# A change to a kernel

A Trainium2 kernel in raw Bass. Each change is traced through the code before it is run; then its result is given, and at the end why.

## The inputs

From the reference program:

~~~python
kernel_name = 'mk_decoder_postln_d1_seqx_r8_78e86b'
~~~

The reference program's inputs, by name, type and shape:

~~~text
x: float32 [16, 56, 256]
ctx_2048: float32 [16, 1500, 256]
mask_BxSxS2_ff0: float32 [16, 56, 1500]
L0_attn_Wq: float32 [256, 256]
L0_attn_bq: float32 [256]
L0_attn_Wk: float32 [256, 256]
L0_attn_bk: float32 [256]
L0_attn_Wv: float32 [256, 256]
L0_attn_bv: float32 [256]
L0_attn_Wo: float32 [256, 256]
L0_attn_bo: float32 [256]
L0_xattn_wq: float32 [256, 256]
L0_xattn_bq: float32 [256]
L0_xattn_wk: float32 [256, 256]
L0_xattn_bk: float32 [256]
L0_xattn_wv: float32 [256, 256]
L0_xattn_bv: float32 [256]
L0_xattn_wo: float32 [256, 256]
L0_xattn_bo: float32 [256]
L0_ffn_gate_w: float32 [8, 256]
L0_ffn_W: float32 [256, 256]
L0_ffn_atoms: float32 [64, 2048]
L0_ffn_expert_atom_weights: float32 [8, 64]
L0_ffn_importance: float32 [8, 2048]
L0_ffn_mask_idx: int32 [2048]
~~~

## The kernel

This version passes the check below. Parts that the changes do not touch are left out, as marked.

~~~python
import concourse.bass as bass
from concourse import mybir
from contextlib import ExitStack
F32 = mybir.dt.float32
F32R = mybir.dt.float32r
BF16 = mybir.dt.bfloat16
I32 = mybir.dt.int32
U32 = mybir.dt.uint32
ALU = mybir.AluOpType
ACT = mybir.ActivationFunctionType
AX = mybir.AxisListType
B, S, D = 16, 56, 256
# ... lines 13 to 16 left out
T = B * S
TT = 2 * S
NT = T // TT
HALF = T // 2
HT = HALF // TT
# ... lines 22 to 30 left out
E, A_ATOMS, NS = 8, 64, 2048
# ... lines 32 to 42 left out
def self_attention_phase(nc, io, keep):
    ctx = ExitStack()
    with ctx:
        sb = lambda n, s, d=F32: ctx.enter_context(nc.sbuf_tensor(n, s, d))
        sem = lambda n: ctx.enter_context(nc.semaphore(n))
# ... lines 48 to 52 left out
        x_sb = sb("x_sb", [TT, NT, D])
# ... lines 54 to 65 left out
        def tokens_in(buf):
            return buf[0:TT].rearrange("p u n c -> p (u n c)")[:, 0:NT * D].rearrange("p (i d) -> p i d", i=NT)
        resid = tokens_in(relu_neg)
        stats = sb("stats", [TT, NT, 6])
        mv = sb("mv", [TT, NT, 2])
        var_eps = sb("var_eps", [TT, NT])
        minus_half = sb("minus_half", [TT, NT])
        rstd = sb("rstd", [TT, NT])
# ... lines 74 to 81 left out
        x_scale = sb("x_scale", [TT, NT])
        x_inv = sb("x_inv", [TT, NT])
        x_tmp = tokens_in(phi)
        x_int = split(w_raw[0:TT].rearrange("p n k d -> p (n k d)")[:, NT * D:NT * D + NT * D // 2].bitcast(BF16), NT)
# ... lines 86 to 88 left out
        query = resid
        q_scaled = split(w_raw[0:TT].rearrange("p n k d -> p (n k d)")[:, 0:NT * D], NT)
# ... lines 91 to 124 left out
        rstd_ready = sem("rstd_ready")
# ... lines 126 to 145 left out
        def batches(h):
            return slice(h * B // 2, (h + 1) * B // 2)
# ... lines 148 to 151 left out
        def row(ap, n):
            return ap.unsqueeze(0).broadcast_to([n, D])
        with nc.Block() as block:
            @block.sync
            def _(sp):
# ... lines 157 to 162 left out
                for h in range(2):
                    for m in range(KT):
                        bs = slice(h * B // 2, (h + 1) * B // 2)
# ... lines 166 to 170 left out
            def _(pool):
# ... lines 172 to 191 left out
                for h in range(2):
                    g = slice(h * HT, (h + 1) * HT)
                    pool.wait_ge(var_ready, h + 1)
                    nc.gpsimd.tensor_tensor(rstd[:, g], var_eps[:, g], minus_half[:, g], ALU.pow).then_inc(rstd_ready, 1)
                pool.wait_ge(rstd_ready, 2)
                for i in range(HT + 1, NT):
                    nc.gpsimd.tensor_scalar(keep["x1"][:, i], resid[:, i], mv[:, i, 0:1], rstd[:, i:i + 1],
                                            ALU.subtract, ALU.mult).then_inc(x1_pool, 1)
# ... lines 200 to 294 left out
            def _(act):
# ... lines 296 to 304 left out
                nc.scalar.activation(neg_bias[:], qkv_bias[:], ACT.Copy, scale=-1.0).then_inc(identb_ready, 1)
# ... lines 306 to 319 left out
                for u in range(4):
                    h, e = divmod(u, KT)
                    for n in range(2):
                        act.wait_ge(qkv_in_psum, 3 * u + n + 1)
                        src = ps[:, 3 * (u % 2) + n, 0:HALF]
                        nc.scalar.activation(relu_neg[:, u, n], src, ACT.Relu, scale=-1.0,
                                             bias=neg_bias[:, n, e:e + 1]).then_inc(relus, 1)
                        nc.scalar.activation(relu_pos[:, u, n], src, ACT.Relu,
                                             bias=qkv_bias[:, n, e:e + 1]).then_inc(relus, 1)
                    act.wait_ge(relus, 4 * u + 4)
                    nc.scalar.activation(relu_neg[:, u], relu_neg[:, u], ACT.Exp, scale=-1.0).then_inc(exps, 1)
# ... lines 331 to 338 left out
                nc.scalar.activation(wq_scale_row[:], ps[0:TT, 7, 0:D], ACT.Copy, scale=SCALE).then_inc(row_ready, 1)
                act.wait_ge(mask_ready, 1)
                for n in range(4):
                    m, h = n % 2, n // 2
                    act.wait_ge(qT_in_psum, n + 1)
                    for e in range(2):
                        nc.scalar.activation(qbd_hi[:, m, batches(h), e], qT(m, h), ACT.Identity, scale=head_mask[:, e:e + 1]).then_inc(qbd_hi_ready, 1)
            @block.vector
            def _(dve):
# ... lines 348 to 359 left out
                nc.vector.tensor_scalar(wq_scale[:], wq_scale[:], 1.0 / QMAX, QEPS, ALU.mult, ALU.max).then_inc(wq_steps, 1)
# ... lines 361 to 363 left out
                for e in range(KT):
                    nc.vector.tensor_scalar(diag[:, e], keep["ident"][:], wq_scale[:, e:e + 1], None, ALU.mult).then_inc(diag_ready, 1)
                dve.wait_ge(wq_steps, 3)
                for e in range(KT):
                    nc.vector.tensor_scalar(wq_tmp[:, e], w_raw[:, XQ, e], wq_inv[:, e:e + 1], ROUND, ALU.mult, ALU.add).then_inc(wq_steps, 1)
                dve.wait_ge(wq_steps, 5)
                nc.vector.tensor_scalar(wq_tmp[:], wq_tmp[:], ROUND, QMAX, ALU.subtract, ALU.min).then_inc(wq_steps, 1)
# ... lines 371 to 376 left out
                nc.vector.tensor_tensor(x_sb[:], x_sb[:], bo_row[:].unsqueeze(1).broadcast_to([TT, NT, D]), ALU.add).then_inc(xbo_ready, 1)
                nc.vector.tensor_scalar(xbq_row[:], xbq_row[:], SCALE, None, ALU.mult).then_inc(xbo_ready, 1)
                def weight_lo(k):
# ... lines 380 to 382 left out
                    nc.vector.tensor_tensor(lo[:], split(ps[:, 6 + k % 2], KT), hi[:].bitcast(F32), ALU.subtract).then_inc(wT_lo, 1)
                for u in range(4):
# ... lines 385 to 389 left out
                    nc.vector.scalar_tensor_tensor(out=kv[:, u], in0=ps[:, 3 * (u % 2) + 2, 0:HALF], scalar=qkv_bias[:, 2, e:e + 1],
                                                   in1=phi[:, u, 0], op0=ALU.add, op1=ALU.mult).then_inc(v_used, 1)
                    dve.wait_ge(v_used, u + 1)
                    nc.vector.tensor_tensor_scan(kv_sum[:, u], keep_going[:], kv[:, u], 0.0, ALU.mult, ALU.add).then_inc(scanned, 1)
                    dve.wait_ge(scanned, u + 1)
                    nc.vector.scalar_tensor_tensor(out=context[:, e, h * HALF:(h + 1) * HALF], in0=kv_sum[:, u], scalar=SCALE,
                                                   in1=phi[:, u, 1], op0=ALU.mult, op1=ALU.mult).then_inc(context_ready, 1)
# ... lines 397 to 401 left out
                for h in range(2):
                    for i in range(h * HT, (h + 1) * HT):
                        if i % 2 == 0:
                            dve.wait_ge(attn_in_psum, i // 2 + 1)
                        nc.vector.tensor_tensor(resid[:, i], ps[0:TT, i // 2, (i % 2) * D:(i % 2 + 1) * D], x_sb[:, i], ALU.add).then_inc(resid_ready, 1)
                    for i in range(h * HT, (h + 1) * HT):
                        dve.wait_ge(resid_ready, i + 1)
                        nc.vector.bn_stats(stats[:, i], resid[:, i]).then_inc(stats_ready, 1)
                    for i in range(h * HT, (h + 1) * HT):
                        dve.wait_ge(stats_ready, i + 1)
                        nc.vector.bn_aggr(mv[:, i], stats[:, i]).then_inc(mv_ready, 1)
                    g = slice(h * HT, (h + 1) * HT)
                    dve.wait_ge(mv_ready, (h + 1) * HT)
                    nc.vector.tensor_scalar(var_eps[:, g], mv[:, g, 1], LN_EPS, None, ALU.add).then_inc(var_ready, 1)
                def scaled_query(i):
                    if i % 2 == 0:
                        dve.wait_ge(q_in_psum, i // 2 + 1)
                    nc.vector.scalar_tensor_tensor(out=q_scaled[:, i], in0=ps[0:TT, i // 2, (i % 2) * D:(i % 2 + 1) * D],
                                                   scalar=x_scale[:, i:i + 1], in1=wq_scale_row[:], op0=ALU.mult, op1=ALU.mult).then_inc(q_scaled_ready, 1)
                def biased_query(h):
                    g = slice(h * HT, (h + 1) * HT)
                    dve.wait_ge(q_scaled_ready, (h + 1) * HT)
                    nc.vector.tensor_tensor(query[:, g], q_scaled[:, g], xbq_row[:].unsqueeze(1).broadcast_to([TT, HT, D]), ALU.add).then_inc(query_ready, HT)
                for i in range(HT + 1):
                    if i % HT == 0:
                        dve.wait_ge(rstd_ready, i // HT + 1)
                    nc.vector.tensor_scalar(keep["x1"][:, i], resid[:, i], mv[:, i, 0:1], rstd[:, i:i + 1],
                                            ALU.subtract, ALU.mult).then_inc(x1_ready, 1)
                for h in range(2):
                    g = slice(h * HT, (h + 1) * HT)
# ... lines 432 to 434 left out
                    nc.vector.tensor_reduce(x_scale[:, g], keep["x1"][:, g], AX.X, ALU.max, apply_absolute_value=True).then_inc(x_steps, 1)
                    dve.wait_ge(x_steps, 4 * h + 1)
                    nc.vector.tensor_scalar(x_scale[:, g], x_scale[:, g], 1.0 / QMAX, QEPS, ALU.mult, ALU.max).then_inc(x_steps, 1)
# ... lines 438 to 440 left out
                    for i in range(h * HT, (h + 1) * HT):
                        ins = nc.vector.tensor_scalar(x_tmp[:, i], keep["x1"][:, i], x_inv[:, i:i + 1], ROUND, ALU.mult, ALU.add)
                    ins.then_inc(x_steps, 1)
                    dve.wait_ge(x_steps, 4 * h + 4)
                    for i in range(h * HT, (h + 1) * HT):
                        nc.vector.tensor_scalar(x_int[:, i], x_tmp[:, i], ROUND, QMAX, ALU.subtract, ALU.min).then_inc(x_int_ready, 1)
# ... lines 447 to 456 left out
                for i in range(HT, NT):
                    scaled_query(i)
                biased_query(1)
                for n in range(4):
                    m, h = n % 2, n // 2
                    dve.wait_ge(qbd_hi_ready, 2 * n + 2)
                    for e in range(2):
                        nc.vector.scalar_tensor_tensor(out=qbd_lo[:, m, batches(h), e], in0=qT(m, h), scalar=head_mask[:, e:e + 1],
                                                       in1=qbd_hi[:, m, batches(h), e].bitcast(F32), op0=ALU.mult, op1=ALU.subtract).then_inc(qbd_lo_ready, 1)
# ... lines 466 to 489 left out
NST = NS // P
# ... lines 491 to 505 left out
def expert_room(keep):
# ... lines 507 to 509 left out
    def take(which, cols, rows=P, dt=None):
        view = room[which][0:rows, at[which]:at[which] + cols]
        at[which] += cols
        return view.bitcast(dt) if dt else view
    return {
        "pick_r": split(take("room", NST * D), NST),
        "c_stack": take("room", HALF),
        "xg": [take("room", HALF, dt=F32) for j in range(XG_ROOM)] + [take("v", HALF) for j in range(XG_ROOM, NST - 1)]
# ... lines 518 to 523 left out
        "col_i": take("context", NST, dt=I32),
        "idx_col": take("context", NST, dt=I32),
        "row_i": take("context", NST, dt=I32),
        "row_f": take("context", NST),
# ... lines 528 to 530 left out
def half_of(h):
    return slice(h * HALF, (h + 1) * HALF)
# ... lines 533 to 546 left out
def gather_on_gpsimd(nc, pool, io, keep, h, j):
    e = expert_room(keep)
    nc.gpsimd.indirect_dma_start(e["xg"][j], None, io["x2T"][h], bass.IndirectOffsetOnAxis(ap=e["col_i"][:, j:j + 1], axis=0)
# ... lines 550 to 556 left out
def result_on_gpsimd(nc, pool, keep, tile):
    pool.wait_ge(keep["var_ready"], tile + 1)
    t = slice(tile, tile + 1)
    nc.gpsimd.tensor_tensor(keep["rstd"][:, t], keep["var_eps"][:, t], keep["minus_half"][:, t], ALU.pow).then_inc(keep["rstd_ready"], 1)
# ... lines 561 to 580 left out
def late_unit_on_tensor(nc, keep, u, h, bank):
    kind, p, q = u
    tiles = range(h * HT, (h + 1) * HT)
# ... lines 584 to 601 left out
    elif kind == "T":
        for j, i in enumerate(tiles):
            last = nc.tensor.transpose(bank[:, j * TT:(j + 1) * TT], keep["x1"][:, i, p * P:(p + 1) * P], keep["ident"][0:TT, 0:TT])
# ... lines 605 to 626 left out
def late_unit_on_vector(nc, dve, keep, u, h, bank, tile, in_psum, in_value, out, out_value, read=True, chain=True):
    kind, p, q = u
    done = tile * R_STEPS
    steps = keep["r_steps"]
# ... lines 631 to 635 left out
    if u == ("R", 0, 0):
        nc.vector.reciprocal(k["rsum"][:], k["sums"][:, bass.ds(2 * tile, 2)]).then_inc(steps, 1)
        dve.wait_ge(steps, done + 1)
        nc.vector.tensor_tensor(k["r_norm"][:], bank[0:PN].rearrange("p (k d) -> p k d", d=PD),
                                k["rsum"][:].rearrange("p b k -> p (b k)").unsqueeze(2).broadcast_to([PN, 2 * NP, PD]),
                                ALU.mult).then_inc(out, 1)
    elif u == ("R", 1, 0):
# ... lines 643 to 649 left out
        nc.vector.tensor_scalar(k["r_scale"][:], k["r_scale"][:], 1.0 / QMAX, QEPS, ALU.mult, ALU.max).then_inc(steps, 1)
# ... lines 651 to 653 left out
        nc.vector.tensor_scalar(k["r_tmp"][:], k["r_sb"][:], k["r_inv"][:, 0:1], ROUND, ALU.mult, ALU.add).then_inc(steps, 1)
        dve.wait_ge(steps, done + 5)
        nc.vector.tensor_scalar(k["r_int"][:], k["r_tmp"][:], ROUND, QMAX, ALU.subtract, ALU.min).then_inc(k["r_int_ready"], 1)
    elif u == ("R", 2, 0):
        nc.vector.tensor_scalar(k["r_intT"][:], split(bank.bitcast(BF16)[:, 0:KT * TT], KT), -QMAX, None, ALU.max).then_inc(out, 1)
    elif u == ("R", 3, 0):
        if read:
            nc.vector.scalar_tensor_tensor(out=k["r_tmp"][:], in0=bank[0:TT, 0:D], scalar=k["r_scale"][:, 0:1],
                                           in1=k["wo_scale_row"][:], op0=ALU.mult, op1=ALU.mult).then_inc(out, 1)
        if not chain:
            return
        dve.wait_ge(out, out_value)
        nc.vector.tensor_tensor(k["resid"][:], k["r_tmp"][:], k["x1"][:, tile], ALU.add).then_inc(steps, 1)
        dve.wait_ge(steps, done + 6)
        nc.vector.bn_stats(k["stats"][:], k["resid"][:]).then_inc(steps, 1)
        dve.wait_ge(steps, done + 7)
        nc.vector.memset(k["r_cell"][:], 0.0).then_inc(steps, 1)
        nc.vector.bn_aggr(k["mv"][:], k["stats"][:]).then_inc(steps, 1)
        dve.wait_ge(steps, done + 9)
        nc.vector.tensor_scalar(k["var_eps"][:, bass.ds(tile, 1)], k["mv"][:, 1:2], LN_EPS, None, ALU.add).then_inc(k["var_ready"], 1)
    elif kind == "T":
        dve.wait_ge(k["x2T_hi_ready"], KT * h + p + 1)
        hi, lo = x2T_parts(keep, h)
        nc.vector.tensor_tensor(lo[:, p], bank[:, 0:HALF], hi[:, p].bitcast(F32), ALU.subtract).then_inc(out, 1)
    elif u == ("L", 0, 0):
        nc.vector.tensor_copy(k["logitsT"][:], bank[0:E, 0:HALF]).then_inc(out, 1)
    elif u == ("L", 1, 0):
        nc.vector.tensor_scalar(k["logits"][:], bank[0:TT, 0:HT * E].rearrange("p (i e) -> p i e", e=E), CLIP, -CLIP, ALU.min, ALU.max).then_inc(out, 1)
        dve.wait_ge(out, out_value)
        route_on_vector(nc, dve, keep, h)
    else:
        dve.wait_ge(k["c_hi_ready"], h + 1)
        nc.vector.tensor_tensor(expert_room(k)["c_lo"][:, half_of(h)], bank[0:E, 0:HALF], shares_stack(k, h)[0:E].bitcast(F32), ALU.subtract).then_inc(out, 1)
def route_on_vector(nc, dve, keep, h):
    k, steps, first = keep, keep["route_steps"], h * ROUTE_STEPS
    for i in range(HT):
        nc.vector.max(k["top"][:, i], k["logits"][:, i]).then_inc(steps, 1)
    dve.wait_ge(steps, first + HT)
    nc.vector.tensor_tensor(k["gap"][:], k["top"][:, :, 1], k["top"][:, :, 0], ALU.subtract).then_inc(steps, 1)
    for i in range(HT):
        nc.vector.max_index(k["top_i"][:, i], k["top"][:, i], k["logits"][:, i]).then_inc(steps, 1)
    dve.wait_ge(steps, first + 2 * HT + 1)
    nc.vector.tensor_copy(k["top_f"][:], k["top_i"][:]).then_inc(steps, 1)
def shares_on_vector(nc, dve, keep, h):
    k, steps, first = keep, keep["route_steps"], h * ROUTE_STEPS + 2 * HT + 2
    route, hit, hit_w = k["route"], k["hit"], k["hit_w"]
    dve.wait_ge(k["egap_ready"], h + 1)
    nc.vector.tensor_scalar(k["den"][:], k["egap"][:], 1.0, None, ALU.add).then_inc(steps, 1)
    dve.wait_ge(steps, first + 1)
    nc.vector.reciprocal(route[:, 0], k["den"][:]).then_inc(steps, 1)
    dve.wait_ge(steps, first + 2)
    nc.vector.tensor_tensor(route[:, 1], k["egap"][:], route[:, 0], ALU.mult).then_inc(steps, 1)
    dve.wait_ge(k["channels"], 2)
    for n in range(2):
        nc.vector.tensor_tensor(hit[:, n], expert_room(k)["expert_row"].unsqueeze(1).broadcast_to([TT, HT, E]),
                                k["top_f"][:, :, n:n + 1].broadcast_to([TT, HT, E]), ALU.is_equal).then_inc(steps, 1)
    dve.wait_ge(steps, first + 5)
    for n in range(2):
        nc.vector.tensor_tensor(hit_w[:, n], hit[:, n], route[:, n].unsqueeze(2).broadcast_to([TT, HT, E]), ALU.mult).then_inc(steps, 1)
    dve.wait_ge(steps, first + 7)
# ... lines 714 to 721 stand in the diff
        sb = lambda n, s, d=F32: ctx.enter_context(nc.sbuf_tensor(n, s, d))
        sem = lambda n: ctx.enter_context(nc.semaphore(n))
        v_sb = keep["v_sb"]
        cT_hi, cT_lo, k_hi, k_lo, context = projection_room(keep)
        k_stack = keep["k_stack"]
        q_stack = sb("q_stack", [STACK * PD, 2, NP, PN], F32R)
        mask_sb = sb("mask_sb", [PN, 2, L])
        scores = sb("scores", [PN, 2, L])
        shift = sb("shift", [PN, 2])
        wait_cell = sb("wait_cell", [PN, 1])
        probsT = sb("probsT", [LT, 2, NL, PN])
        x1 = keep["x1"]
        room = v_sb[:, 1].rearrange("p l d -> p (l d)")
        wo_raw, w_raw, wo_tmp = (split(room[:, n * KT * D:(n + 1) * KT * D], KT) for n in range(3))
        diag = split(room[:, 3 * KT * D:3 * KT * D + KT * P], KT)
        wo_int = split(room[:, 4 * KT * D:4 * KT * D + KT * D // 2].bitcast(BF16), KT)
        ones = room[:, 5 * KT * D:5 * KT * D + TT]
        bo_row = room[0:TT, 5 * KT * D + TT:5 * KT * D + TT + D]
        importance = sb("importance", [P, E * NS // P])
        gate = probsT[0:E].rearrange("p h j n -> p (h j n)")[:, 0:NS]
        atoms = scores[0:A_ATOMS].rearrange("p h l -> p (h l)")[:, 0:NS]
        w8_lo = k_stack[0:E, NP - 2:NP].rearrange("p k l -> p (k l)")[:, 0:NS]
        wo_scale = sb("wo_scale", [P, KT])
        wo_inv = sb("wo_inv", [P, KT])
        gate_raw = sb("gate_raw", [E, D])
        atom_w = sb("atom_w", [E, A_ATOMS])
        atom_shift = sb("atom_shift", [E, 1])
        atom_sum = sb("atom_sum", [E, 1])
        atom_rsum = sb("atom_rsum", [E, 1])
        atom_p = sb("atom_p", [E, A_ATOMS])
        atom_pn = sb("atom_pn", [E, A_ATOMS])
        atom_pT = sb("atom_pT", [A_ATOMS, E])
        ps_scores = ctx.enter_context(nc.psum_tensor("ps_scores", [P, NC, 512], F32))
        ps_T = ctx.enter_context(nc.psum_tensor("ps_T", [P, 2, 512], F32))
        ps_proj = ctx.enter_context(nc.psum_tensor("ps_proj", [P, 2, 512], F32))
        psb_proj, psb_scores = ps_proj[:, :, :].bitcast(BF16), ps_scores[:, :, :].bitcast(BF16)
        ps_out = ctx.enter_context(nc.psum_tensor("ps_out", [P, 512], F32))
        ctx_in = keep["ctx_in"]
        mask_in = [sem(f"mask_in{a}") for a in range(2)]
        q_in = [sem(f"q_in{a}") for a in range(2)]
        k_in = [sem(f"k_in{p}") for p in range(NP)]
        unit_in_psum = sem("unit_in_psum")
        hi_ready = sem("hi_ready")
        unit_out = sem("unit_out")
        scores_in_psum = sem("scores_in_psum")
        scores_ready = sem("scores_ready")
        wait_taken = sem("wait_taken")
        probs_ready = sem("probs_ready")
        probsT_in_psum = sem("probsT_in_psum")
# ... lines 771 to 795 left out
        with nc.Block() as block:
            @block.sync
            def _(sp):
# ... lines 799 to 806 left out
                def load_weights():
                    rows = lambda w: w.rearrange("(k p) d -> p k d", p=P)
                    row = lambda v: v.unsqueeze(0).broadcast_to([TT, D])
# ... lines 810 to 819 left out
                def stack_k(m):
                    for k in range(GP):
                        rows = slice(k * PD, (k + 1) * PD)
# ... lines 823 to 871 left out
            def _(pool):
                pool.wait_ge(load["bo"], 16)
                nc.gpsimd.tensor_tensor(x1[:], x1[:], bo_row.unsqueeze(1).broadcast_to([TT, NT, D]), ALU.add).then_inc(x1_bo_ready, 1)
                nc.gpsimd.memset(keep["minus_half"][:], -0.5).then_inc(keep["half_set"], 1)
                pool.wait_ge(keep["half_set"], 1)
                for i in range(NT - 2):
# ... lines 878 to 880 left out
                result_on_gpsimd(nc, pool, keep, NT - 2)
# ... lines 882 to 885 left out
                for j in range(NST):
# ... lines 887 to 891 left out
                    if j == NST - 1:
# ... lines 893 to 895 left out
            def _(pe):
                def terms(w_hi, w_lo, x_hi, x_lo):
                    return ((w_hi, x_hi), (w_hi, x_lo), (w_lo, x_hi))
                def unit(first, at, n, u, a):
# ... lines 900 to 920 left out
                    elif kind == "K":
                        pe.wait_ge(unit_out, first + at[("X", q, 1)] + 1 + 2)
                        c, e = slice(q * LC, (q + 1) * LC), slice(p * P, (p + 1) * P)
# ... lines 924 to 927 left out
                    else:
                        pe.wait_ge(unit_out, first + at[("X", (2 * p + 1) // TC, 1)] + 1 + 2)
                        for j in range(2):
                            c = slice((2 * p + j) * LT, (2 * p + j + 1) * LT)
# ... lines 932 to 1035 left out
            def _(act):
                def unit_hi(first, at, n, u):
# ... lines 1038 to 1046 left out
                    else:
# ... lines 1048 to 1053 left out
                        nc.scalar.activation(k_hi[:, q * LC:(q + 1) * LC], src, ACT.Identity,
                                             bias=keep["xbk"][:, p:p + 1]).then_inc(hi_ready, 1)
                def exponentials(b, t):
                    act.wait_ge(scores_ready, b * NP + t + 1)
                    nc.scalar.activation(scores[:, t % 2], scores[:, t % 2], ACT.Exp, scale=-1.0, bias=shift[:, t % 2:t % 2 + 1],
# ... lines 1059 to 1092 left out
                def prepare(n):
                    if n == 1:
# ... lines 1095 to 1099 left out
                        nc.scalar.activation(atom_p[:], atom_w[:], ACT.Exp, bias=atom_shift[:, 0:1], accum_out=atom_sum[:, 0:1]).then_inc(atom_exp, 1)
                        act.wait_ge(load["imp"], 16)
                        nc.scalar.activation(importance[:], importance[:], ACT.Exp, scale=-1.0).then_inc(gate_exp, 1)
# ... lines 1103 to 1126 left out
            def _(dve):
                def unit_rest(first, at, n, u, a, out=True, chain=True):
# ... lines 1129 to 1141 left out
                    if kind == "X":
                        c = slice(p * LC, (p + 1) * LC)
                        nc.vector.tensor_tensor(cT_lo[:, q, c], ps_proj[:, bank, 0:LC], cT_hi[:, q, c].bitcast(F32),
                                                ALU.subtract).then_inc(unit_out, 1)
                    else:
                        c = slice(q * LC, (q + 1) * LC)
                        nc.vector.scalar_tensor_tensor(out=k_lo[:, c], in0=ps_proj[:, bank, 0:LC], scalar=keep["xbk"][:, p:p + 1],
                                                       in1=k_hi[:, c].bitcast(F32), op0=ALU.add, op1=ALU.subtract).then_inc(unit_out, 1)
                def masked_scores(b, half, a, t, before):
# ... lines 1151 to 1158 left out
                    nc.vector.tensor_tensor_reduce(out=split(scores[:, t % 2], NC), in0=ps_scores[0:PN, :, 0:LC],
                                                   in1=split(mask_sb[:, a], NC), scale=-1.0, scalar=BIG, op0=ALU.add, op1=ALU.min,
# ... lines 1161 to 1192 left out
                def prepare(n):
                    if n == 1:
# ... lines 1195 to 1200 left out
                        nc.vector.tensor_scalar(wo_scale[:], wo_scale[:], 1.0 / QMAX, QEPS, ALU.mult, ALU.max).then_inc(wo_steps, 1)
                        dve.wait_ge(wo_steps, 2)
                        nc.vector.reciprocal(wo_inv[:], wo_scale[:]).then_inc(wo_steps, 1)
                        for e in range(KT):
                            nc.vector.tensor_scalar(diag[:, e], keep["ident"][:], wo_scale[:, e:e + 1], None, ALU.mult).then_inc(diag_ready, 1)
                        dve.wait_ge(wo_steps, 3)
                        for e in range(KT):
                            nc.vector.tensor_scalar(wo_tmp[:, e], wo_raw[:, e], wo_inv[:, e:e + 1], ROUND, ALU.mult, ALU.add).then_inc(wo_steps, 1)
                        dve.wait_ge(wo_steps, 5)
                        nc.vector.tensor_scalar(wo_tmp, wo_tmp, ROUND, QMAX, ALU.subtract, ALU.min).then_inc(wo_steps, 1)
# ... lines 1211 to 1213 left out
                        nc.vector.tensor_tensor(keep["wT_lo"][:], split(ps_scores[:, 0], KT), keep["wT_hi"][:].bitcast(F32), ALU.subtract).then_inc(wT_lo_ready, 1)
                        dve.wait_ge(prepared_out, GATE_T)
                        nc.vector.tensor_tensor(keep["gateT_lo"][:], split(ps_out[:, 0:KT * E], KT), keep["gateT_hi"][:].bitcast(F32), ALU.subtract).then_inc(wT_lo_ready, 1)
                    if n == 2:
# ... lines 1218 to 1220 left out
                        nc.vector.tensor_scalar(atom_pn[:], atom_p[:], atom_rsum[:, 0:1], None, ALU.mult).then_inc(atom_steps, 1)
# ... lines 1222 to 1225 left out
                    if n == 5:
# ... lines 1227 to 1229 left out
                        nc.vector.tensor_tensor(g, ps_scores[0:E, 0:NC], g, ALU.mult).then_inc(gate_steps, 1)
                        g = gate[:, NC * 512:NS]
                        nc.vector.tensor_tensor(g, ps_T[0:E, 0], g, ALU.mult).then_inc(gate_steps, 1)
                    if n == 6:
                        dve.wait_ge(w8_hi_ready, 1)
                        nc.vector.tensor_tensor(w8_lo, gate, keep["w_stack"][0:E].bitcast(F32), ALU.subtract).then_inc(w8_lo_ready, 1)
# ... lines 1236 to 1253 left out
                def beside(t):
# ... lines 1255 to 1257 left out
                    for j in range(NST * t // NP, NST * (t + 1) // NP):
# ... lines 1259 to 1262 left out
def kept(nc, ctx):
    sb = lambda n, s, d=F32: ctx.enter_context(nc.sbuf_tensor(n, s, d))
    return {
# ... lines 1266 to 1268 left out
        "x1": sb("x1", [TT, NT, D]),
        "k_stack": sb("k_stack", [P, NP, L], F32R),
        "context": sb("ctx_rows", [P, NL * D]),
        "ctx_in": [ctx.enter_context(nc.semaphore(f"ctx_in{c}")) for c in range(NC)],
        "q_stored": ctx.enter_context(nc.semaphore("q_stored")),
        "stored": ctx.enter_context(nc.semaphore("stored")),
# ... lines 1275 to 1288 left out
def kept_later(nc, ctx):
    sb = lambda n, s, d=F32: ctx.enter_context(nc.sbuf_tensor(n, s, d))
    sem = lambda n: ctx.enter_context(nc.semaphore(n))
    return {
# ... lines 1293 to 1295 left out
        "r_norm": sb("r_norm", [PN, 2 * NP, PD]),
        "r_sb": sb("r_sb", [TT, D]),
        "r_scale": sb("r_scale", [TT, 1]),
        "r_inv": sb("r_inv", [TT, 1]),
        "r_tmp": sb("r_tmp", [TT, D]),
        "r_int": sb("r_int", [TT, D], BF16),
        "r_intT": sb("r_intT", [P, KT, TT], BF16),
        "resid": sb("resid_x", [TT, D]),
        "stats": sb("stats_x", [TT, 6]),
        "mv": sb("mv_x", [TT, 2]),
        "var_eps": sb("var_eps_x", [TT, NT]),
        "minus_half": sb("minus_half_x", [TT, NT]),
        "rstd": sb("rstd_x", [TT, NT]),
        "r_cell": sb("r_cell", [TT, 1]),
        "logitsT": sb("logitsT", [E, HALF]),
        "logits": sb("logits", [TT, HT, E]),
        "top": sb("top", [TT, HT, 8]),
        "top_i": sb("top_i", [TT, HT, 8], U32),
        "top_f": sb("top_f", [TT, HT, 8]),
        "gap": sb("gap", [TT, HT]),
        "egap": sb("egap", [TT, HT]),
        "den": sb("den", [TT, HT]),
        "route": sb("route", [TT, 2, HT]),
        "hit": sb("hit", [TT, 2, HT, E]),
        "hit_w": sb("hit_w", [TT, 2, HT, E]),
        "shares": sb("shares", [TT, HT, E]),
        "r_steps": sem("r_steps"),
        "r_int_ready": sem("r_int_ready"),
        "var_ready": sem("var_x_ready"),
        "rstd_ready": sem("rstd_x_ready"),
        "half_set": sem("half_set"),
        "channels": sem("channels"),
        "idx_col_in": sem("idx_col_in"),
        "row_steps": sem("row_steps"),
        "col_ready": sem("col_ready"),
        "stack_cleared": sem("stack_cleared"),
        "x2T_full": sem("x2T_full"),
        "x2T_stored": [sem(f"x2T_stored{h}") for h in range(2)],
        "xg_in": [sem(f"xg_in{j}") for j in range(NST // 2)],
        "x2T_hi_ready": sem("x2T_hi_ready"),
        "route_steps": sem("route_steps"),
        "egap_ready": sem("egap_ready"),
        "c_hi_ready": sem("c_hi_ready"),
        "c_stacked": [sem(f"c_stacked{h}") for h in range(2)],
    }
LAG = 3
BUFS = LAG + 1
UNIT = [(h, j) for h in range(2) for j in range(NST)]
HIDDEN_AT = {1: [1], 2: [2], 3: [3], 7: [4, 5], 9: [6], 11: [7], 15: [8]}
# ... lines 1345 to 1351 stand in the diff
        sb = lambda n, s, d=F32: ctx.enter_context(nc.sbuf_tensor(n, s, d))
        sem = lambda n: ctx.enter_context(nc.semaphore(n))
        keep["x2T_hi1"] = sb("x2T_hi1", [P, KT, HALF], F32R)
        keep["x2T_lo1"] = sb("x2T_lo1", [P, KT, HALF], F32R)
        keep["c_stack1"] = sb("c_stack1", [P, HALF], F32R)
        e = expert_room(keep)
        pick_r, xg = e["pick_r"], e["xg"]
        wT_hi, wT_lo, w_stack, x2 = (keep[n] for n in ("wT_hi", "wT_lo", "w_stack", "x1"))
        prod = sb("prod", [P, BUFS, HALF])
        stacks = keep["k_stack"][:].rearrange("p k l -> p (k l)")
        prod_hi, prod_lo = (split(stacks[:, k * BUFS * HALF:(k + 1) * BUFS * HALF], BUFS) for k in range(2))
        ffT = sb("ffT", [P, KT, T])
        resid3 = y_sb = sb("y_sb", [TT, NT, D])
        stats = sb("stats3", [TT, NT, 6])
# ... lines 1366 to 1371 stand in the diff
        vals_in_psum = sem("vals_in_psum")
        prod_ready = sem("prod_ready")
        prod_hi_ready = sem("prod_hi_ready")
        lo_pool = sem("lo_pool")
        lo_dve = sem("lo_dve")
        contributed = sem("contributed")
        ff_copied = sem("ff_copied")
        ff_in_psum = sem("ff_in_psum")
        resid3_ready = sem("resid3_ready")
        stats_ready = sem("stats3_ready")
# ... lines 1382 to 1393 stand in the diff
            if on_pool(n):
                engine.wait_ge(lo_pool, lo_before(n, True) + 1)
            else:
                engine.wait_ge(lo_dve, lo_before(n, False) + 1)
        with nc.Block() as block:
# ... lines 1399 to 1409 stand in the diff
                def low(n):
                    if on_pool(n):
                        pool.wait_ge(prod_hi_ready, n + 1)
                        if n >= BUFS:
                            pool.wait_ge(contributed, n - BUFS + 1)
                        nc.gpsimd.tensor_tensor(prod_lo[:, n % BUFS], prod[:, n % BUFS], prod_hi[:, n % BUFS].bitcast(F32), ALU.subtract).then_inc(lo_pool, 1)
                for n in range(NST):
                    low(n)
                    if n == POW_AT:
                        result_on_gpsimd(nc, pool, keep, NT - 1)
                pool.wait_ge(keep["x2T_stored"][1], 16)
# ... lines 1421 to 1436 stand in the diff
                    x2T_hi, x2T_lo = x2T_parts(keep, h)
                    if h == 1:
                        pe.wait_ge(late_out, 1 + HIDDEN.index(("T", 1, 0)))
                    for m in range(KT):
                        e = slice(m * P, (m + 1) * P)
                        mm = [t for k in range(KT) for t in ((wT_hi[:, k, e], x2T_hi[:, k]), (wT_hi[:, k, e], x2T_lo[:, k]),
                                                             (wT_lo[:, k, e], x2T_hi[:, k]))]
                        for n, (w, x) in enumerate(mm):
                            nc.tensor.matmul(ps[:, 4 + 2 * h + m, 0:HALF], w, x, start=n == 0, stop=False)
                def values(n):
                    h, j = UNIT[n]
                    if n >= 2:
                        pe.wait_ge(prod_ready, n - 1)
                    if j == 0:
                        pe.wait_ge(keep["c_stacked"][h], 32)
                    nc.tensor.matmul(ps[:, 2 + n % 2, 0:HALF], w_stack[:, j * P:(j + 1) * P], shares_stack(keep, h),
                                     start=True, stop=True).then_inc(vals_in_psum, 1)
                def scatter(n):
                    h, j = UNIT[n]
                    wait_lo(pe, n)
                    for m in range(KT):
                        for part in (prod_hi, prod_lo):
                            last = nc.tensor.matmul(ps[:, 4 + 2 * h + m, 0:HALF], pick_r[:, j, m * P:(m + 1) * P], part[:, n % BUFS],
                                                    start=False, stop=j == NST - 1 and part is prod_lo)
                    last.then_inc(contributed, 1)
                def hidden(k):
                    u, h = HIDDEN[k], 1
                    if k >= 2:
                        pe.wait_ge(late_out, k - 1)
                    if u in (("R", 1, 0), ("R", 3, 0), ("L", 0, 0), ("L", 1, 0)):
                        pe.wait_ge(late_out, k)
                    if u == ("R", 2, 0):
                        pe.wait_ge(keep["r_int_ready"], NT)
                    if u == ("T", 0, 0):
                        pe.wait_ge(keep["r_steps"], NT * R_STEPS)
                    if u == ("C", 0, 0):
                        pe.wait_ge(keep["route_steps"], 2 * ROUTE_STEPS)
                    late_unit_on_tensor(nc, keep, u, h, ps[:, k % 2]).then_inc(late_in_psum, 1)
                def back(h):
                    pe.wait_ge(ff_copied, KT * (h + 1))
                    for j, i in enumerate(tiles(h)):
                        for m in range(KT):
                            last = nc.tensor.transpose(ps[0:TT, 4 + 2 * h + j // 2, (j % 2) * D + m * P:(j % 2) * D + (m + 1) * P],
                                                       ffT[:, m, i * TT:(i + 1) * TT], keep["ident"][:])
                        if j % 2:
                            last.then_inc(ff_in_psum, 1)
                hidden(0)
                values(0)
                values(1)
                hidden(1)
                dense(0)
                pe.wait_ge(keep["row_steps"], 2 + NST)
                for h in range(2):
                    for j in range(NST):
                        n = h * NST + j
                        if n >= 2:
                            values(n)
                        if j >= LAG:
                            scatter(n - LAG)
                        if n == BACK_AT:
                            back(0)
                        if h == 0 and n > 1:
                            for k in HIDDEN_AT.get(n, []):
                                hidden(k)
                    if h == 0:
                        dense(1)
                    for n in range((h + 1) * NST - LAG, (h + 1) * NST):
                        scatter(n)
                back(1)
            @block.scalar
            def _(act):
                def hidden(k):
                    u = HIDDEN[k]
                    if u[0] in "TC":
                        act.wait_ge(late_in_psum, k + 1)
                        late_unit_on_scalar(nc, keep, u, 1, ps[:, k % 2])
                    if u == ("T", KT - 1, 0):
                        store_transposed(act, io, keep, 1)
                def copied(h):
# ... lines 1516 to 1521 stand in the diff
                        act.wait_ge(prod_ready, n + 1)
                        if n >= BUFS:
                            act.wait_ge(contributed, n - BUFS + 1)
                        nc.scalar.activation(prod_hi[:, n % BUFS], prod[:, n % BUFS], ACT.Copy).then_inc(prod_hi_ready, 1)
                        if h == 0:
                            for k in HIDDEN_AT.get(n, []):
                                hidden(k)
                        if n == GAP_AT:
# ... lines 1530 to 1536 stand in the diff
                    for j, i in enumerate(tiles(h)):
                        if j % 2 == 0:
                            dve.wait_ge(ff_in_psum, 2 * h + j // 2 + 1)
                        nc.vector.tensor_tensor(resid3[:, i], ps[0:TT, 4 + 2 * h + j // 2, (j % 2) * D:(j % 2 + 1) * D], x2[:, i], ALU.add).then_inc(resid3_ready, 1)
                    g = slice(h * HT, (h + 1) * HT)
                    for i in tiles(h):
                        dve.wait_ge(resid3_ready, i + 1)
                        nc.vector.bn_stats(stats[:, i], resid3[:, i]).then_inc(stats_ready, 1)
                    for i in tiles(h):
                        dve.wait_ge(stats_ready, i + 1)
# ... lines 1547 to 1556 stand in the diff
                    if not on_pool(n):
                        dve.wait_ge(prod_hi_ready, n + 1)
                        if n >= BUFS:
                            dve.wait_ge(contributed, n - BUFS + 1)
                        nc.vector.tensor_tensor(prod_lo[:, n % BUFS], prod[:, n % BUFS], prod_hi[:, n % BUFS].bitcast(F32), ALU.subtract).then_inc(lo_dve, 1)
                late(0)
                for h in range(2):
                    for j in range(NST):
                        n = h * NST + j
                        dve.wait_ge(keep["xg_in"][j // 2], 32 * (h + 1))
                        dve.wait_ge(vals_in_psum, n + 1)
                        if n >= BUFS:
                            wait_lo(dve, n - BUFS)
                        nc.vector.tensor_tensor(prod[:, n % BUFS], ps[:, 2 + n % 2, 0:HALF], xg[j], ALU.mult).then_inc(prod_ready, 1)
                        if n > 0:
                            low(n - 1)
                        if n == SHARES_AT:
                            shares_on_vector(nc, dve, keep, 1)
                        if h == 0:
                            for k in HIDDEN_AT.get(n, []):
                                late(k)
                        if n == CENTRE_AT:
# ... lines 1579 to 1587 stand in the diff
        self_attention_phase(nc, io, keep)
        keep.update(kept_later(nc, ctx))
        cross_attention_phase(nc, io, keep)
        feed_forward_phase(nc, io, keep)
_INS = ["x", "ctx_2048", "mask_BxSxS2_ff0",
        "L0_attn_Wq", "L0_attn_bq", "L0_attn_Wk", "L0_attn_bk", "L0_attn_Wv", "L0_attn_bv", "L0_attn_Wo", "L0_attn_bo",
        "L0_xattn_wq", "L0_xattn_bq", "L0_xattn_wk", "L0_xattn_bk", "L0_xattn_wv", "L0_xattn_bv", "L0_xattn_wo", "L0_xattn_bo",
        "L0_ffn_gate_w", "L0_ffn_W", "L0_ffn_atoms", "L0_ffn_expert_atom_weights", "L0_ffn_importance", "L0_ffn_mask_idx"]
def kernel(**inputs):
    import numpy as np
    import concourse.bacc as bacc
    from concourse import mybir as mb
    from concourse.bass_utils import run_bass_kernel_spmd
    nc = bacc.Bacc("TRN2", target_bir_lowering=False, num_devices=1)
    arrays, io = {}, {}
    for name in _INS:
        a = np.ascontiguousarray(inputs[name])
        arrays[f"in_{name}"] = a
        io[name] = nc.dram_tensor(f"in_{name}", a.shape, mb.dt.from_np(a.dtype), kind="ExternalInput").ap()
    io["ctx"], io["mask"] = io["ctx_2048"], io["mask_BxSxS2_ff0"]
    io["out"] = nc.dram_tensor("out_0", (B, S, D), F32, kind="ExternalOutput").ap()
    for name in ("q_hi", "q_lo"):
        io[name] = nc.dram_tensor(name, (KT, P, B, PN), F32, kind="Internal").ap()
    io["x2T"] = [nc.dram_tensor(f"x2T{h}", (D, HALF), F32, kind="Internal").ap() for h in range(2)]
    io["gate"] = nc.dram_tensor("gate", (E, NS), F32, kind="Internal").ap()
    build_program(nc, io)
    r = run_bass_kernel_spmd(nc, [arrays], core_ids=[0])
    return r.results[0]["out_0"]
~~~

## The check

Each version is built for the chip and then run in the instruction-level simulator with its race detector on. The run must end, and the outputs must be finite and agree with the reference within bounds. A version can fail by a data race, a semaphore race, a deadlock, NaN or inf, wrong values, a read of memory that it has not written, or a refusal by the build. The simulator fills memory that was never written with NaN and refuses most reads of bytes that still belong to an earlier tile. The race detector takes semaphore waits and drains, with what follows from them, as order. Queue order serves between TensorE's matmuls and transposes, except in the row-tile case below; on another engine it does not order a compute instruction's write after an earlier compute instruction's read, whatever the distance. It also counts as data races, when nothing orders them, two engines on one PSUM bank and 32-partition quadrant, reads included; two matmuls from different row tiles of one tiling mode into one bank and quadrant; and two Pool instructions in which different Q7 cores both read or both write the same 16 partitions, the cores being counted from each operand's start partition. A wait on an engine's compute instruction covers its earlier compute instructions. Most reads of SBUF or PSUM bytes last written under another tensor's name are refused, padding included.

## Change 1, to the kernel above

~~~diff
--- before.py
+++ after.py
@@ -714,8 +714,9 @@
     nc.vector.tensor_tensor(k["shares"][:], hit_w[:, 0], hit_w[:, 1], ALU.add).then_inc(steps, 1)
 def centre(nc, dve, keep, tile):
     dve.wait_ge(keep["rstd_ready"], tile + 1)
-    nc.vector.tensor_scalar(keep["x1"][:, tile], keep["resid"][:], keep["mv"][:, 0:1], keep["rstd"][:, bass.ds(tile, 1)],
-                            ALU.subtract, ALU.mult).then_inc(keep["r_steps"], 2)
+    nc.vector.scalar_tensor_tensor(out=keep["x1"][:, tile], in0=keep["resid"][:], scalar=keep["mv"][:, 0:1],
+                                   in1=keep["rstd"][:, tile:tile + 1].broadcast_to([TT, D]),
+                                   op0=ALU.subtract, op1=ALU.mult).then_inc(keep["r_steps"], 2)
 def cross_attention_phase(nc, io, keep):
     ctx = ExitStack()
     with ctx:
@@ -1345,7 +1346,8 @@
 CENTRE_AT, POW_AT = 5, 2
 GAP_AT, SHARES_AT = 12, 13
 BACK_AT, COPY_AT, NORMALISE_AT = NST + 5, NST + 2, NST + 7
-POOL_FROM = NST + 9
+POOL_UNTIL, POOL_AGAIN = 9, (NST + 9, NST + 11, NST + 13)
+SHIFT_AT, CENTRED_AT = NST + 12, NST + 12
 def feed_forward_phase(nc, io, keep):
     ctx = ExitStack()
     with ctx:
@@ -1366,6 +1368,7 @@
         mv = sb("mv3", [TT, NT, 2])
         var_eps = sb("var_eps3", [TT, NT])
         rstd = sb("rstd3", [TT, NT])
+        shift3 = sb("shift3", [TT, NT])
         ps = ctx.enter_context(nc.psum_tensor("psC", [P, 8, 512], F32))
         late_in_psum = sem("late_in_psum")
         late_out = sem("late_out")
@@ -1382,12 +1385,16 @@
         mv_ready = sem("mv3_ready")
         var_ready = sem("var3_ready")
         rstd_ready = sem("rstd3_ready")
-        y_ready = [sem(f"y_ready{h}") for h in range(2)]
+        shift_ready = sem("shift3_ready")
+        y_ready = [sem(f"y_ready{n}") for n in range(3)]
         stored = keep["stored"]
         def tiles(h):
             return range(h * HT, (h + 1) * HT)
+        def store(engine, which):
+            out = io["out"].rearrange("b s d -> (b s) d").rearrange("(i p) d -> p i d", p=TT)
+            engine.dma_start(out[:, which[0]:which[-1] + 1], y_sb[:, which[0]:which[-1] + 1]).then_inc(stored, 16)
         def on_pool(n):
-            return n < NST or n >= POOL_FROM
+            return n < POOL_UNTIL or n in POOL_AGAIN
         def lo_before(n, pool):
             return sum(on_pool(k) == pool for k in range(n))
         def wait_lo(engine, n):
@@ -1399,11 +1406,11 @@
             @block.sync
             def _(sp):
                 stack_shares(sp, keep, 1, late_out, len(HIDDEN))
-                for h in range(2):
-                    sp.wait_ge(y_ready[h], HT)
-                    sp.dma_start(io["out"].rearrange("b s d -> (b s) d").rearrange("(i p) d -> p i d", p=TT)[:, h * HT:(h + 1) * HT],
-                                 y_sb[:, h * HT:(h + 1) * HT]).then_inc(stored, 16)
-                sp.wait_ge(stored, 32)
+                sp.wait_ge(y_ready[0], HT)
+                store(sp, tiles(0))
+                sp.wait_ge(y_ready[1], HT // 2)
+                store(sp, tiles(1)[:HT // 2])
+                sp.wait_ge(stored, 48)
             @block.gpsimd
             def _(pool):
                 nc.gpsimd.memset(keep["c_stack1"][:].bitcast(F32), 0.0).then_inc(keep["stack_cleared"], 1)
@@ -1421,16 +1428,13 @@
                 for j in range(NST):
                     pool.wait_ge(prod_ready, j + 1)
                     gather_on_gpsimd(nc, pool, io, keep, 1, j)
-                for n in range(NST, len(UNIT)):
-                    low(n)
                 for h in range(2):
                     g = slice(h * HT, (h + 1) * HT)
                     pool.wait_ge(var_ready, h + 1)
                     nc.gpsimd.tensor_tensor(rstd[:, g], var_eps[:, g], keep["minus_half"][:, g], ALU.pow).then_inc(rstd_ready, 1)
                     if h == 0:
-                        pool.wait_ge(rstd_ready, 1)
-                        for i in tiles(0):
-                            nc.gpsimd.tensor_scalar(y_sb[:, i], resid3[:, i], mv[:, i, 0:1], rstd[:, i:i + 1], ALU.subtract, ALU.mult).then_inc(y_ready[0], 1)
+                        for n in range(NST, len(UNIT)):
+                            low(n)
             @block.tensor
             def _(pe):
                 def dense(h):
@@ -1516,6 +1520,10 @@
                     act.wait_ge(contributed, (h + 1) * NST)
                     for m in range(KT):
                         nc.scalar.activation(ffT[:, m, half_of(h)], ps[:, 4 + 2 * h + m, 0:HALF], ACT.Copy).then_inc(ff_copied, 1)
+                def centred(h, which):
+                    act.wait_ge(shift_ready, h + 1)
+                    for i in which:
+                        nc.scalar.activation(y_sb[:, i], resid3[:, i], ACT.Identity, scale=rstd[:, i:i + 1], bias=shift3[:, i:i + 1]).then_inc(y_ready[2 * h], 1)
                 for h in range(2):
                     for j in range(NST):
                         n = h * NST + j
@@ -1530,7 +1538,12 @@
                             gap_on_scalar(nc, act, keep, 1)
                         if n == COPY_AT:
                             copied(0)
+                        if n == CENTRED_AT:
+                            centred(0, tiles(0))
                 copied(1)
+                centred(1, tiles(1)[HT // 2:])
+                act.wait_ge(y_ready[2], HT // 2)
+                store(act, tiles(1)[HT // 2:])
             @block.vector
             def _(dve):
                 def normalise(h):
@@ -1547,10 +1560,10 @@
                         nc.vector.bn_aggr(mv[:, i], stats[:, i]).then_inc(mv_ready, 1)
                     dve.wait_ge(mv_ready, (h + 1) * HT)
                     nc.vector.tensor_scalar(var_eps[:, g], mv[:, g, 1], LN_EPS, None, ALU.add).then_inc(var_ready, 1)
-                def centred(h):
+                def shifted(h):
+                    g = slice(h * HT, (h + 1) * HT)
                     dve.wait_ge(rstd_ready, h + 1)
-                    for i in tiles(h):
-                        nc.vector.tensor_scalar(y_sb[:, i], resid3[:, i], mv[:, i, 0:1], rstd[:, i:i + 1], ALU.subtract, ALU.mult).then_inc(y_ready[h], 1)
+                    nc.vector.scalar_tensor_tensor(out=shift3[:, g], in0=mv[:, g, 0], scalar=-1.0, in1=rstd[:, g], op0=ALU.mult, op1=ALU.mult).then_inc(shift_ready, 1)
                 def late(k):
                     late_unit_on_vector(nc, dve, keep, HIDDEN[k], 1, ps[:, k % 2], NT - 1, late_in_psum, k + 1, late_out, k + 1)
                 def low(n):
@@ -1579,9 +1592,13 @@
                             centre(nc, dve, keep, NT - 1)
                         if n == NORMALISE_AT:
                             normalise(0)
+                        if n == SHIFT_AT:
+                            shifted(0)
                 low(n)
                 normalise(1)
-                centred(1)
+                shifted(1)
+                for i in tiles(1)[:HT // 2]:
+                    nc.vector.tensor_scalar(y_sb[:, i], resid3[:, i], mv[:, i, 0:1], rstd[:, i:i + 1], ALU.subtract, ALU.mult).then_inc(y_ready[1], 1)
 def build_program(nc, io):
     with ExitStack() as ctx:
         keep = kept(nc, ctx)
~~~

### Trace

1. Hunks in order, with NST=16, NT=8, HT=4, TT=112, HALF=448, BUFS=4, LAG=3.
 - `centre`: `tensor_scalar` becomes `scalar_tensor_tensor`; rstd becomes a broadcast tensor operand; `r_steps` still +2.
 - Constants: POOL_UNTIL=9, POOL_AGAIN=(25,27,29), SHIFT_AT=CENTRED_AT=28.
 - New SBUF `shift3` [112,8]: 32 bytes a partition.
 - New semaphore `shift_ready`; `y_ready` becomes three; helper `store`; new `on_pool`.
 - SP: two stores and a wait for 48.
 - Pool: late lows move after the first pow; centring removed.
 - ACT: `centred` copies at n=28 and at the end, plus one store.
 - DVE: `shifted` replaces `centred`; tiles 4 and 5 are normalised last.

2. `centre` operands. in0 is resid [112,256], the scalar is mv[:, 0:1], and in1 is rstd [112,1] broadcast to [112,256]; all are fp32 in SBUF from partition 0, so there is no quadrant mismatch. The result is (resid − mean)·rstd, as before. `dve.wait_ge(keep["rstd_ready"], tile + 1)` follows Pool's pow, which waited on `var_ready`, so mv and resid are covered too.
 Is `tile:tile + 1` a legal index where `bass.ds(tile, 1)` stood? In the feed-forward phase, tile is NT−1=7, a plain integer. The cross-attention caller is left out, and the neighbouring `bass.ds` uses hint that tile may be a loop value there. For a plain integer, a slice by an index expression is an ordinary form of the language, and `keep["x1"][:, tile]` already takes the value. No printed line shows a refusal; some doubt stays.

3. Who owns each low? Pool: 0..8, 25, 27, 29. DVE: 9..24, 26, 28, 30, 31. Pool's loop `for n in range(NST): low(n)` covers 0..8 and its later loop covers 25, 27, 29. On DVE, `low(n - 1)` covers up to 30, and the trailing `low(n)` with n=31 covers the last. Counts: `wait_lo` for 25 asks lo_pool ≥ 9+1=10, which is Pool's tenth low. For 9 it asks lo_dve ≥ 1. For 31 it asks 19+1=20, and DVE issues 16+4=20. All agree.

4. Slot reuse across the owner change. DVE low(9) writes prod_lo slot 1, last written by Pool's low(5). It waits contributed ≥ 6, which is scatter(5), and scatter(5) waited lo_pool ≥ 6. Pool's low(25) waits contributed ≥ 22, hence scatter(21) and DVE's low(21). DVE's product 29 overwrites prod slot 1 after `wait_lo(dve, 25)`, and low(25) itself waited prod_hi_ready ≥ 26, so both readers are past. ACT's prod_hi n waits contributed ≥ n−3, which implies low(n−4). These orders hold for every slot.

5. Can the earlier DVE lows stall the hidden chain? At DVE n=13, low(12) waits contributed ≥ 9: scatter(8) comes in PE iteration 11, whose values(11) needs prod_ready 10. Then shares waits egap_ready 2, which ACT gives at n=12 after prod_hi 12. PE hidden(8) at n=15 follows scatter(12), needing low(12), already issued. ACT hidden(8) follows prod_hi 15, and DVE late(8) waits on that. At n=7, PE scatter(4) needs Pool low(4), whose own waits are prod_hi_ready ≥ 5 and contributed ≥ 1. No cycle appears in the first half.

6. The second half. ACT copied(0) at n=18 waits contributed 16, reached by scatter(15) before PE enters h=1. PE back(0) at n=21 follows scatter(18), which needs DVE low(18) issued at n=19. DVE normalise(0) at n=23 waits ff_in_psum 2, then raises var_ready.
 Pool must have finished all gathers first: the last waits prod_ready 16, so it has. Its pow then gives rstd_ready 1. DVE at n=28 needs lows only up to 24, so shifted(0) is reached; ACT centred(0) at n=28 gets shift_ready 1. DVE n=29 needs Pool low(25), which needs prod_hi 26, issued by ACT before its n=28 wait. DVE n=31 needs low(27), likewise.

7. The tail. scatter(29) needs Pool low(29), which needs prod_hi 30 and contributed 26. Both come without var_ready 2. Then copied(1), back(1), normalise(1), var_ready 2, pow, rstd_ready 2, shifted(1), shift_ready 2, centred(1). The chain runs forward only.

8. Gathers now start earlier: previously low(15) ended before them, now low(8) does. Does the gather for half 1 overwrite live xg? `pool.wait_ge(prod_ready, j + 1)` closes each j's own reader, and x2T_stored[1] precedes. The definition of xg[15] is left out, so its aliasing cannot be read; its gather still waits prod_ready 16.

9. Semaphore xg_in under that earlier start. Gather (1,8) can add 16 to xg_in[4] while DVE stands at j=9 waiting ≥ 32. Could a wrong increment meet that wait? DVE already waited ≥ 32 on the same semaphore at j=8, before product 8, and gather (1,8) is issued only after product 8. Both first-half increments therefore precede the new one, and the wait at j=9 is already met by them alone. Half 1 waits 64, the full sum of four DMAs. The Trainium skill warns about two in-flight DMAs on one semaphore with partial thresholds; 32 and 64 are full thresholds here. A strict detector might still dislike the overlap, which leaves a small risk.

10. `shifted`: in0 mv[:, g, 0] is [112,4] with step 2, in1 rstd[:, g] is [112,4], and the immediate is −1. It gives −mean·rstd. mv was waited by mv_ready, rstd by rstd_ready. shift3 is written over columns 0..3 before shift_ready 1, and over 4..7 before 2, so no unwritten element is read.

11. ACT `centred`: y = rstd·resid + shift, which equals (resid − mean)·rstd. Both scale and bias are [112,1] pointers, which the skill's ScalarE page allows. resid3 and y_sb are one tensor, so this is in place with identical access patterns. DVE's add and bn_stats on those tiles precede the shift_ready increment, and Pool's rstd reaches ACT through DVE's wait. Tiles 0..3 on ACT at n=28 are disjoint from tiles 4..7 that normalise(1) writes.

12. Final split: `tiles(1)[:HT // 2]` is tiles 4 and 5 on DVE, `[HT // 2:]` is 6 and 7 on ACT. DVE has waited stats_ready and rstd_ready 2 before writing. y_ready[0] receives 4, y_ready[1] receives 2, and y_ready[2·1] receives 2; the three waits ask 4, 2, 2. The stores cover 0..3, 4..5 and 6..7. stored receives 3·16=48, the whole of SP's wait, whichever queue finishes first. The ACT store is legal: ACT issues HWDGE DMAs.

13. PSUM: the moved lows and the new centring touch SBUF only. Banks 0 to 7 keep their printed waits; DVE reads banks 4 and 5 in normalise(0) after ff_in_psum, as dense(1) and scatter for h=1 use banks 6 and 7. Pool touches no PSUM.

14. Weighing. No traced place reaches a failure. The riskiest new access is ACT's in-place write of y_sb over resid3, closed by `act.wait_ge(shift_ready, h + 1)`. Remaining doubts are the slice index in `centre` for an unseen caller (a build refusal) and the overlap on xg_in (a semaphore race). The forecast is that the version passes.

Verdict before the run: it passes the check (chance of passing: 71 in 100).

### Result

The version deadlocked.

~~~text
DeadlockException: Deadlock detected!
simulate(): machine quiescent with 14 timeline(s) still parked — deadlock:
  Core 0: DVE waits for PE, PE waits for DVE.
  Core 0: DVE is stuck at I-12790 (EventSemaphore, just before kernel.py:1583): vals_in_psum (Sem238) is 16 and must be >= 17. PE I-12388 (Matmult, kernel.py:1456) would add 1, but comes 5 instructions after I-12382, where PE is stuck; 15 more instructions would add to it.
  Core 0: PE is stuck at I-12382 (Matmult, kernel.py:1463): lo_dve (Sem242) is 6 and must be >= 7. DVE I-12794 (TensorTensor, kernel.py:1574) would add 1, but comes 3 instructions after I-12790, where DVE is stuck; 13 more instructions would add to it.
  Core 0: SP is stuck at I-12089 (DMACopy, kernel.py:1395): y_ready0 (Sem252) is 0 and must be >= 4. ACT I-12619 (Activation, kernel.py:1526) would add 1, but comes 28 instructions after I-12577, where ACT is stuck; 3 more instructions would add to it.
  Core 0: PL is stuck at I-12187 (TensorTensor, kernel.py:1434): var3_ready (Sem249) is 0 and must be
~~~

## Trying a fix

DVE waits for `vals_in_psum` 17 and holds 16, so it stands before product 16. PE waits for `lo_dve` 7 and holds 6. DVE owns lows from 9 on, so the seventh is low(15): PE stands in scatter(15). PE issues scatters 13 to 15 after the h=0 loop and before values(16), the seventeenth increment. DVE issues `low(n - 1)` only after product n, so low(15) follows the wait for values(16). `POOL_UNTIL` 9 set this off; Pool formerly owned low(15). SP's `y_ready0` follows from it; the Pool line is cut. DVE must issue low(15) before its n=16 waits. Doing so at n=15 keeps the new owners, whereas giving it back to Pool would hold up its gathers. The other boundary, low(31), already has its trailing call.

~~~diff
--- before.py
+++ after.py
@@ -1582,6 +1582,8 @@
                             wait_lo(dve, n - BUFS)
                         nc.vector.tensor_tensor(prod[:, n % BUFS], ps[:, 2 + n % 2, 0:HALF], xg[j], ALU.mult).then_inc(prod_ready, 1)
-                        if n > 0:
+                        if n > 0 and n != NST:
                             low(n - 1)
+                        if n == NST - 1:
+                            low(n)
                         if n == SHARES_AT:
                             shares_on_vector(nc, dve, keep, 1)
~~~

Low(15) now waits `prod_hi_ready` 16, which ACT gives before hidden(8), and `contributed` 12, from scatter(11) in PE iteration 14. Neither needs late(8) or values(16), so PE can pass scatter(15). Each low is still issued once, in rising order, so every `wait_lo` count holds. No space is added. The risk is a fault the deadlock hid: the new centring on ACT, or Pool's lows after the first pow. Their waits, recounted, run forward. Chance of passing: 88 in 100.

The patched version passed the check.

The pass confirms that issuing `low(15)` in trip 15 cures the deadlock without undoing the change; the patched version was not run on a chip. `low(15)` now stands before `late(8)`, but both of its waits follow from ACT's `prod_hi` 15, which by step 5 `late(8)` had to wait for already. "DVE must issue low(15) before its n=16 waits" is too strong: the sentence after it names Pool as another possible owner, and PE could issue `values(16)` before the drain. No other printed place needs the mend.

## Why change 1 failed

The rule is that a lagged item which the consumer needs to finish its drain has to be issued before the producer's wait for what that consumer issues after the drain. The wait in question is `dve.wait_ge(vals_in_psum, n + 1)`, and the drain is `for n in range((h + 1) * NST - LAG, (h + 1) * NST)`.

The same drain stood in the passing kernel. There `n < NST` gave `low(15)` to Pool, whose call waits only on `prod_hi_ready` and `contributed`.

By the code, a chip would hang as well, since both engines wait in program order on semaphores that only the other raises (not run).

The trace in hindsight. Step 6 went wrong: "ACT copied(0) at n=18 waits contributed 16, reached by scatter(15) before PE enters h=1." It placed `scatter(15)` correctly ahead of h=1, but never asked where DVE issues `low(15)`. Step 3 had already given lows 9 to 24 to DVE, and step 5 had used the one-trip lag when it put `low(12)` at n=13.

Step 5 stopped at n=15 and step 6 resumed at n=18, so trips 16 and 17 were not run by hand. Step 7's "The chain runs forward only" holds for the h=1 tail, where the trailing `low(n)` waits on no further product.

The patched version keeps what steps 2 and 9 doubted, the slice index and the `xg_in` overlap, and it passed. The overlap is safe because the new increments are ordered after those that the wait counted, as step 9 argued.

To carry over. When lagged work moves from one engine to another, trace the trip at each loop seam: check that the new owner issues the last item of a half before any wait that the consumer satisfies only after draining that half.
